# A change to a kernel

A Trainium2 kernel in Tile. Each change is traced through the code before it is run; then its result is given, and at the end why.

## The inputs

The reference program's inputs, by name, type and shape:

~~~text
L0_attn_x: float32 [8, 1024, 256]
L0_attn_Mq: float32 [256, 512]
L0_attn_Mk: float32 [256, 512]
L0_attn_Mv: float32 [256, 256]
L0_ffn_w_gate: float32 [704, 256]
L0_ffn_w_up: float32 [704, 256]
L0_ffn_w_down: float32 [256, 704]
L1_attn_w_qkv: float32 [256, 768]
L1_attn_b_qkv: float32 [768]
L1_attn_g_q: float32 [16]
L1_attn_be_q: float32 [16]
L1_attn_g_k: float32 [16]
L1_attn_be_k: float32 [16]
L1_attn_w_proj: float32 [256, 256]
L1_attn_b_proj: float32 [256]
L1_ffn_W: float32 [256, 256]
L1_ffn_b: float32 [256]
L1_ffn_R: float32 [8, 256]
L1_ffn_A: float32 [8, 16, 256]
L1_ffn_B: float32 [8, 256, 16]
~~~

## The kernel

This version passes the check below.

~~~python
from contextlib import ExitStack, contextmanager
import concourse.bass as bass
import concourse.tile as tile
from concourse import mybir
from concourse.masks import make_identity
from concourse._compat import with_exitstack
F32 = mybir.dt.float32
AF = mybir.ActivationFunctionType
ALU = mybir.AluOpType
AX = mybir.AxisListType
PSUM = bass.MemoryType.PSUM
P = 128
SOON, LAG = 1, 2
class Clock:
    time = 0
class Thread:
    def __init__(self, clock, gen):
        self.clock, self.gen = clock, gen
        self.over = False
        self.advance()
    def advance(self):
        try:
            self.cost = next(self.gen)
        except StopIteration:
            self.over = True
        self.since = self.clock.time
    def ready(self):
        while not self.over:
            if isinstance(self.cost, Streams):
                yield from self.cost.ready()
                if not self.cost.over():
                    return
            elif isinstance(self.cost, tuple):
                yield self
                return
            elif self.clock.time < self.since + self.cost:
                return
            self.advance()
class Streams:
    def __init__(self, clock, gens, width):
        self.clock, self.todo, self.live, self.width = clock, list(gens), [], width
    def over(self):
        self.live = [t for t in self.live if not t.over]
        return not self.todo and not self.live
    def ready(self):
        while not self.over():
            while self.todo and len(self.live) < self.width:
                self.live.append(Thread(self.clock, self.todo.pop(0)))
            for t in self.live:
                yield from t.ready()
            if not any(t.over for t in self.live):
                return
class Side:
    def __init__(self, clock, gen, total, first, last):
        self.thread = Thread(clock, gen)
        self.left = list(total)
        self.plan(first, last)
    def plan(self, first, last, keep=False, ahead=0):
        self.first, self.last, self.keep = first, last, keep
        self.rank = last - ahead
        return self
    def piece(self, thread):
        self.left = [max(0.0, a - c) for a, c in zip(self.left, thread.cost)]
        thread.advance()
def interleave(clock, main, sides, pace=0.0):
    sides = sorted(sides, key=lambda s: s.last)
    urgent = sorted(sides, key=lambda s: s.rank)
    step = -1
    room, later, left = [0.0, 0.0], 0.8, 0.0
    for spent in main:
        clock.time += 1
        if spent is None:
            room = [-1.0, min(0.0, room[1]) + later]
        else:
            step += 1
            room, owed = [], max(-0.7, min(0.0, left))
            for r in range(2):
                need, demand = 0.0, 0.0
                for s in sides:
                    demand += s.left[r]
                    need = max(need, demand / max(1, s.last - step))
                room.append(need)
            room[0] = max(room[0] + pace, 1.5) - spent + owed
            room[1] = max(room[1], 2.0)
            later = 0.4 * room[1]
            room[1] -= later
        def fits(t):
            return not any(c > 0 and c / 2 > r for c, r in zip(t.cost, room))
        for s in urgent:
            while step >= s.first:
                t = next((t for t in s.thread.ready() if fits(t)), None)
                if t is None:
                    break
                room = [r - c for c, r in zip(t.cost, room)]
                s.piece(t)
        if spent is not None:
            left = room[0]
    for s in sides:
        if not s.keep:
            finish(clock, s)
def finish(clock, side):
    while not side.thread.over:
        t = next(side.thread.ready(), None)
        if t is None:
            clock.time += 1
        else:
            side.piece(t)
COSTS = (
    (1.8, 4.8), (66.3, 43.8), (7.0, 4.1), (8.6, 2.8), (16.6, 14.8), (12.0, 4.8), (4.9, 16.4),
    (28.8, 44.8), (0.5, 4.2),
)
@with_exitstack
def transformer_kernel(
    ctx: ExitStack,
    tc: tile.TileContext,
    x_in: bass.AP,
    mq: bass.AP,
    mk: bass.AP,
    mv: bass.AP,
    w_gate: bass.AP,
    w_up: bass.AP,
    w_down: bass.AP,
    w_qkv: bass.AP,
    b_qkv: bass.AP,
    g_q: bass.AP,
    be_q: bass.AP,
    g_k: bass.AP,
    be_k: bass.AP,
    w_proj: bass.AP,
    b_proj: bass.AP,
    ffn_wT: bass.AP,
    ffn_b: bass.AP,
    ffn_rT: bass.AP,
    ffn_aT: bass.AP,
    ffn_bT: bass.AP,
    out: bass.AP,
):
    nc = tc.nc
    B, C, D = x_in.shape
    NT = C // P
    KD = D // P
    H0, K0 = 8, 64
    V0 = D // H0
    NPR = H0 // 2
    FF = w_gate.shape[0]
    BLK = 16
    FCH = [(i * P, min(P, FF - i * P)) for i in range((FF + P - 1) // P)]
    NF = len(FCH)
    HALF = FF // 2
    H1, HD = 16, 16
    NG, HG = 4, 4
    W = HG * HD
    E = ffn_rT.shape[1]
    ER = ffn_aT.shape[1]
    RK = ER // E
    const = ctx.enter_context(tc.tile_pool(name="const", bufs=1))
    work = ctx.enter_context(tc.tile_pool(name="work", bufs=2))
    psum = ctx.enter_context(tc.tile_pool(name="psum", bufs=1, space=PSUM))
    acc_bank = psum.tile([P, 512], F32, name="acc")
    rings, turn = {}, {}
    @contextmanager
    def banks(pairs, singles):
        with tc.tile_pool(name="banks", bufs=1, space=PSUM, reuse_waits="tile") as pool:
            rings["u"] = [pool.tile([P, 2, 512], F32, name=f"pair{i}") for i in range(pairs)]
            rings["m"] = [pool.tile([P, 512], F32, name=f"bank{i}") for i in range(singles)]
            turn.update(u=0, m=singles // 2)
            yield
    clock = Clock()
    turn = {"u": 0, "m": 0}
    def take_bank(ring):
        turn[ring] += 1
        return rings[ring][turn[ring] % len(rings[ring])]
    def psum_u():
        return take_bank("u")
    def psum_m():
        return take_bank("m")
    def flat(t):
        return t.rearrange("p a b -> p (a b)")
    def w_ex(name):
        return work.tile([P, 2, 512], F32, tag="ex", name=name, bufs=4)
    def w3(shape, name):
        return work.tile(shape, F32, tag="w3", name=name, bufs=12)
    def w4(shape, name):
        return work.tile(shape, F32, tag="w4", name=name, bufs=6)
    def w8(shape, name):
        return work.tile(shape, F32, tag="w8", name=name, bufs=4)
    def load_x(b):
        x = work.tile([P, NT, D], F32, tag="x", name=f"x_{b}", bufs=3)
        xv = x_in[b].rearrange("(n p) d -> p n d", p=P)
        for h in range(2):
            s = slice(h * NT // 2, (h + 1) * NT // 2)
            nc.sync.dma_start(out=x[:, s, :], in_=xv[:, s, :])
        return x
    xs = {0: load_x(0)}
    carry = []
    blocks = {}
    ready = {}
    ident = const.tile([P, P], F32, name="ident")
    make_identity(nc, ident)
    neg_half = const.tile([P, 64], F32, name="neg_half")
    nc.vector.memset(neg_half, -0.5)
    order = const.tile([P, E], F32, name="order")
    for e in range(E):
        nc.vector.memset(order[:, e : e + 1], float(E - e))
    def load_kxn(src, name):
        k, n = src.shape
        t = const.tile([P, k // P, n], F32, name=name)
        nc.sync.dma_start(out=t, in_=src.rearrange("(c p) n -> p c n", p=P))
        return t
    mv_sb = load_kxn(mv, "mv_sb")
    mq_sb = load_kxn(mq, "mq_sb")
    mk_sb = load_kxn(mk, "mk_sb")
    def rsqrt(dst, n, step=16):
        for c in range(0, n, step):
            w = min(step, n - c)
            yield 0, 0
            nc.gpsimd.tensor_tensor(
                dst[:, c : c + w], dst[:, c : c + w], neg_half[:, :w], ALU.pow
            )
            if c // step % 2 == 1:
                yield LAG
        yield LAG
    def normalised(dst, x, name):
        yield 0, 1.2
        stats = work.tile([P, 2, 6], F32, tag="ln_stats", name=f"st_{name}", bufs=4)
        mv = work.tile([P, 2, 2], F32, tag="ln_mv", name=f"mv_{name}", bufs=4)
        for i in range(2):
            nc.vector.bn_stats(stats[:, i, :], x[:, i, :])
            nc.vector.bn_aggr(mv[:, i, :], stats[:, i, :])
        rstd = work.tile([P, 2], F32, tag="ln_rstd", name=f"rs_{name}", bufs=4)
        nc.gpsimd.tensor_scalar(rstd, mv[:, :, 1], 1e-5, None, ALU.add)
        nc.gpsimd.tensor_tensor(rstd, rstd, neg_half[:, :2], ALU.pow)
        shift = work.tile([P, 2], F32, tag="ln_shift", name=f"sh_{name}", bufs=4)
        nc.gpsimd.tensor_tensor(shift, mv[:, :, 0], rstd, ALU.mult)
        nc.gpsimd.tensor_scalar(shift, shift, -1.0, None, ALU.mult)
        yield LAG
        yield 0, 0
        for i in range(2):
            nc.scalar.activation(
                dst[:, i, :], x[:, i, :], AF.Identity,
                bias=shift[:, i : i + 1], scale=rstd[:, i : i + 1],
            )
        yield SOON
    def normalised_T(dst, x, name, row=None):
        xn = w3([P, 2, D], f"xn_{name}")
        yield from normalised(xn, x, name)
        yield 0.44, 0
        pt = psum_m().rearrange("p (c t) -> p c t", c=KD)
        for i in range(2):
            for c in range(KD):
                nc.tensor.transpose(
                    pt[:, c, i * P : (i + 1) * P], xn[:, i, c * P : (c + 1) * P], ident
                )
        nc.scalar.copy(dst, pt)
        if row is not None:
            nc.gpsimd.tensor_tensor(x, x, row.unsqueeze(1).to_broadcast([P, 2, D]), ALU.add)
    def layernorm_T(x, name, res, row=None, done=None, width=2):
        xnT = w8([P, KD, C], f"xnT_{name}")
        res["xnT"], res["tiles"] = xnT, 0
        def two(t0):
            while done is not None and done.get("tiles", 0) < t0 + 2:
                yield LAG
            if len(x.shape) == 2:
                part = w3([P, 2, D], f"xp_{name}_{t0}")
                nc.sync.dma_start(
                    out=part,
                    in_=x[t0 * P : (t0 + 2) * P, :].rearrange("(n p) d -> p n d", p=P),
                )
                yield LAG
            else:
                part = x[:, t0 : t0 + 2, :]
            yield from normalised_T(
                xnT[:, :, t0 * P : (t0 + 2) * P], part, f"{name}_{t0}", row
            )
            yield LAG
            res["tiles"] += 2
        yield Streams(clock, [two(t0) for t0 in range(0, NT, 2)], width)
    def fp4(t, n, rows, name, exact=False):
        nb = n // BLK
        T = t[:rows, :n]
        blocks = T.rearrange("p (b k) -> p b k", k=BLK)
        def spread(r):
            return r[:rows, :nb].unsqueeze(2).to_broadcast([rows, nb, BLK])
        def small(tag):
            return work.tile([P, 64], F32, tag=f"q_{tag}", name=f"q_{tag}_{name}", bufs=3)
        yield 0, n / 450
        sc, rec = small("sc"), small("rec")
        m_, s_ = rec[:rows, :nb], sc[:rows, :nb]
        nc.vector.tensor_reduce(s_, blocks, AX.X, ALU.max, apply_absolute_value=True)
        if exact:
            r_ = work.tile([P, 64], F32, tag="q_r", name=f"q_r_{name}", bufs=1)[:rows, :nb]
            nc.vector.tensor_scalar(m_, s_, 1.0 / 6.0, None, ALU.mult)
            nc.vector.scalar_tensor_tensor(r_, m_, -4.0, s_, ALU.mult, ALU.add)
            nc.vector.scalar_tensor_tensor(r_, m_, -2.0, r_, ALU.mult, ALU.add)
            nc.vector.scalar_tensor_tensor(s_, r_, 1.0 / 6.0, m_, ALU.mult, ALU.add)
            nc.vector.tensor_scalar(s_, s_, 1e-12, None, ALU.max)
        else:
            nc.vector.tensor_scalar(s_, s_, 1.0 / 6.0, 1e-12, ALU.mult, ALU.max)
        nc.vector.reciprocal(m_, s_)
        yield 0, n / 700
        c = w3([P, NF * P], f"q_c_{name}")
        K = c[:rows, :n]
        nc.vector.scalar_tensor_tensor(
            blocks, blocks, 1.0 - 2.0**-22, spread(rec), ALU.mult, ALU.mult
        )
        yield SOON
        yield 0, 0
        nc.scalar.activation(K, T, AF.Abs, scale=2.0**22)
        yield SOON
        yield 0, 0
        nc.gpsimd.tensor_scalar(K, K, 1.5 * 2.0**22, None, ALU.max)
        nc.gpsimd.tensor_tensor(T, T, K, ALU.add)
        nc.gpsimd.tensor_tensor(T, T, K, ALU.subtract)
        nc.gpsimd.tensor_tensor(blocks, blocks, spread(sc), ALU.mult)
        yield LAG
    def before_attention0(b, res):
        v = w8([P, NT, D], f"v0_{b}")
        res["v"] = v
        def rest():
            while "xnT" not in res:
                yield LAG
            xnT = res["xnT"]
            for t2 in range(0, NT, 2):
                while res["tiles"] < t2 + 2:
                    yield LAG
                yield 1.7, 0
                pv = psum_m()
                for i in range(2):
                    t = t2 + i
                    for c in range(KD):
                        nc.tensor.matmul(
                            pv[:, i * D : (i + 1) * D],
                            xnT[:, c, t * P : (t + 1) * P],
                            mv_sb[:, c, :],
                            start=(c == 0),
                            stop=(c == KD - 1),
                        )
                nc.scalar.copy(v[:, t2 : t2 + 2, :].rearrange("p t d -> p (t d)"), pv)
            while b == 1 and blocks[0] < NT - 1:
                yield LAG
            for i in range(2):
                yield 1.7, 0
                project0(b, res, 0, i)
        norm = layernorm_T(xs.get(b, x_in[b]), f"a0_{b}", res, width=1 if b == 1 else 2)
        yield Streams(clock, [norm, rest()], 2)
    def project0(b, res, blk, which):
        xnT = res["xnT"]
        w = mk_sb if which else mq_sb
        pp = psum_m()
        ppv = pp.rearrange("p (r t) -> p r t", r=NPR)
        for pr in range(NPR):
            for c in range(KD):
                nc.tensor.matmul(
                    ppv[:, pr, :],
                    w[:, c, pr * P : (pr + 1) * P],
                    xnT[:, c, blk * P : (blk + 1) * P],
                    start=(c == 0),
                    stop=(c == KD - 1),
                )
        dst = w3([P, NPR, P], f"qk0_{b}_{blk}_{which}")
        res[blk, which] = dst
        if which == 0:
            nc.scalar.activation(dst, ppv, AF.Copy, scale=1.0 / float(K0) ** 0.5)
        else:
            nc.scalar.copy(dst, ppv)
            other = w3([P, NPR, P], f"qk0_{b}_{blk}_2")
            res[blk, 2] = other
            for hi in range(2):
                nc.sync.dma_start(
                    out=other[hi * K0 : (hi + 1) * K0], in_=dst[(1 - hi) * K0 : (2 - hi) * K0]
                )
    def attention0(b, res, halves=False):
        x = xs[b]
        v = res["v"]
        N = NT * H0
        exs, zs, vzs = {}, {}, {}
        acc = {}
        def scores(n):
            blk, j = divmod(n, H0)
            q = res[blk, 0]
            s = psum_u()
            for hi in range(2):
                r = slice(hi * K0, (hi + 1) * K0)
                k = res[blk, 1 if j % 2 == hi else 2]
                nc.tensor.matmul(
                    s[:, hi, :],
                    k[r, j // 2, :],
                    q[r, :, :],
                    start=True,
                    stop=True,
                )
            nm = work.tile([P, 1], F32, tag="nm0", name=f"nm0_{b}_{n}", bufs=4)
            nc.vector.tensor_reduce(nm, s, AX.XY, ALU.max, negate=True)
            ex = w_ex(f"ex0_{b}_{n}")
            z = work.tile([P, 1], F32, tag="z0", name=f"z0_{b}_{n}", bufs=4)
            nc.scalar.activation(ex, s, AF.Exp, bias=nm, accum_out=z)
            exs[n], zs[n] = ex, z
        def weights(n):
            j = n % H0
            rz = work.tile([P, 1], F32, tag="rz0", name=f"rz0_{b}_{n}", bufs=4)
            nc.vector.reciprocal(rz, zs.pop(n))
            vz = work.tile([P, H0, V0], F32, tag="vz", name=f"vz_{b}_{n}", bufs=4)
            nc.scalar.activation(vz, v[:, :, j * V0 : (j + 1) * V0], AF.Copy, scale=rz)
            vzs[n] = vz
        def values(n):
            blk, j = divmod(n, H0)
            p, t = divmod(blk, 2)
            if n % (2 * H0) == 0:
                acc[p] = acc_bank.rearrange("p (t h n) -> p t h n", t=2, h=2)
            po, ex, vz = acc[p], exs.pop(n), vzs.pop(n)
            for h in range(H0):
                nc.tensor.matmul(
                    po[(h % 4) * V0 : (h % 4 + 1) * V0, t, h // 4, :],
                    vz[:, h, :],
                    ex[:, h % 2, (h // 2) * P : (h // 2 + 1) * P],
                    start=(j == 0 and h < 4),
                    stop=(j == H0 - 1),
                    skip_group_check=True,
                )
        def finish(p):
            oT = work.tile([P, 512], F32, tag="oT", name=f"oT0_{b}_{p}", bufs=1)
            nc.scalar.copy(oT, acc[p].rearrange("p t h n -> p (t h n)"))
            def rest():
                pt = psum_m()
                for i in range(4):
                    nc.tensor.transpose(
                        pt[:, i * P : (i + 1) * P], oT[:, i * P : (i + 1) * P], ident
                    )
                two = x[:, 2 * p : 2 * p + 2, :].rearrange("p t d -> p (t d)")
                nc.vector.tensor_tensor(two, two, pt, ALU.add)
                ready[b] = 2 * p + 2
            return rest
        def before(n):
            values(n - 2)
            values(n - 1)
            return finish(n // (2 * H0) - 1) if n % (2 * H0) == 0 else None
        rest = None
        for n in range(0, N, 2):
            blk, j = divmod(n, H0)
            blocks[b] = blk
            spent = 0.0
            if n >= 2:
                weights(n - 1)
            scores(n)
            scores(n + 1)
            weights(n)
            if j in (0, 2) and blk + 1 < NT:
                project0(b, res, blk + 1, j // 2)
                spent += 1.7
            if halves:
                clock.time += 1
                yield spent
                spent = 0.0
                clock.time += 1
            else:
                yield None
            if carry:
                carry.pop(0)()
                spent += 0.5
            if rest is not None:
                rest()
                rest = None
                spent += 0.5
            if n >= 2:
                rest = before(n)
            yield spent
        def last():
            weights(N - 1)
            carry.insert(0, before(N))
        carry.append(last)
    wgT = const.tile([P, KD, FF], F32, name="wgT")
    wuT = const.tile([P, KD, FF], F32, name="wuT")
    wdT = const.tile([P, NF, D], F32, name="wdT")
    def prepare_fp4_weights():
        def rows_of(src, dst, nm):
            for i0, i1 in ((0, 2), (2, 4), (4, 5), (5, 6)):
                n = i1 - i0
                r0 = FCH[i0][0]
                rows = FCH[i0][1]
                wq = w4([P, 2 * D], f"{nm}_{i0}")
                nc.sync.dma_start(
                    out=wq[:rows, : n * D].rearrange("p (i d) -> p i d", d=D),
                    in_=src[r0 : r0 + n * rows, :].rearrange("(i p) d -> p i d", p=rows),
                )
                yield from fp4(wq, n * D, rows, f"{nm}_{i0}", exact=True)
                yield 0.44, 0
                pt = psum_m().rearrange("p (c n) -> p c n", c=KD)
                for i in range(n):
                    for c in range(KD):
                        nc.tensor.transpose(
                            pt[:, c, i * P : i * P + rows],
                            wq[:rows, i * D + c * P : i * D + (c + 1) * P],
                            ident[:rows, :rows],
                        )
                nc.scalar.copy(dst[:, :, r0 : r0 + n * rows], pt[:, :, : n * rows])
        def down_rows(i):
            wq = w4([P, NF * P], f"wd_{i}")
            nc.sync.dma_start(out=wq[:, :FF], in_=w_down[i * P : (i + 1) * P, :])
            nc.gpsimd.memset(wq[:, FF:], 0.0)
            yield from fp4(wq, FF, P, f"wd_{i}", exact=True)
            yield from transpose_ff(wdT[:, :, i * P : (i + 1) * P], wq)
        weights_done["fp4"] = False
        parts = [rows_of(w_gate, wgT, "wg"), rows_of(w_up, wuT, "wu"), down_rows(0), down_rows(1)]
        yield Streams(clock, parts, 2)
        weights_done["fp4"] = True
    weights_done = {}
    def transpose_ff(dst, src):
        for f0, f1 in ((0, 4), (4, 6)):
            yield 0.11 * (f1 - f0), 0
            pt = psum_m()
            for f in range(f0, f1):
                nc.tensor.transpose(
                    pt[:, (f - f0) * P : (f - f0 + 1) * P], src[:, f * P : (f + 1) * P], ident
                )
            nc.scalar.copy(
                dst[:, f0:f1, :], pt[:, : (f1 - f0) * P].rearrange("p (f t) -> p f t", t=P)
            )
    def feedforward0(b, done):
        x = xs[b]
        big = w4 if b == 0 else w3
        res = {}
        begun = {"tiles": 0}
        ahead = 3
        done["tiles"] = 0
        def quantised(t2):
            while begun["tiles"] < t2 - ahead or ready.get(b, 0) < t2 + 2:
                yield LAG
            nm = f"{b}_{t2}"
            xq = w3([P, 2, D], f"xq_{nm}")
            yield from normalised(xq, x[:, t2 : t2 + 2, :], f"f0_{nm}")
            xq = xq.rearrange("p i d -> p (i d)")
            yield from fp4(xq, 2 * D, P, f"x_{nm}")
            yield 0.44, 0
            pt = psum_m()
            for i in range(2 * KD):
                nc.tensor.transpose(
                    pt[:, i * P : (i + 1) * P], xq[:, i * P : (i + 1) * P], ident
                )
            xqT = w3([P, 2, KD, P], f"xqT_{nm}")
            nc.scalar.copy(xqT.rearrange("p i c t -> p (i c t)"), pt)
            yield LAG
            res[t2] = xqT
        def product(xqT, i, wT, f):
            s = psum_m()
            for c in range(KD):
                nc.tensor.matmul(
                    s[:, :HALF],
                    xqT[:, i, c, :],
                    wT[:, c, f * HALF : (f + 1) * HALF],
                    start=(c == 0),
                    stop=(c == KD - 1),
                )
            return s[:, :HALF]
        def one(t):
            t2, i = t // 2 * 2, t % 2
            while t2 not in res or begun["tiles"] < t or not weights_done.get("fp4"):
                yield LAG
            nm = f"{b}_{t}"
            xqT = res[t2]
            for f in range(2):
                yield 1.2, 0
                if f == 0:
                    begun["tiles"] += 1
                    h = big([P, NF * P], f"h_{nm}")
                    nc.gpsimd.memset(h[:, FF:], 0.0)
                s = product(xqT, i, wgT, f)
                nc.scalar.activation(h[:, f * HALF : (f + 1) * HALF], s, AF.Silu)
            yield SOON
            for f in range(2):
                yield 1.2, 0.5
                s = product(xqT, i, wuT, f)
                part = h[:, f * HALF : (f + 1) * HALF]
                nc.vector.tensor_tensor(part, part, s, ALU.mult)
            yield from fp4(h, FF, P, f"h_{nm}")
            hT = big([P, NF, P], f"hT_{nm}")
            yield from transpose_ff(hT, h)
            yield LAG
            yield 2.6, 0.4
            po = psum_m()
            for f in range(NF):
                nc.tensor.matmul(
                    po[:, :D], hT[:, f, :], wdT[:, f, :], start=(f == 0), stop=(f == NF - 1)
                )
            nc.vector.tensor_tensor(x[:, t, :], x[:, t, :], po[:, :D], ALU.add)
            done["tiles"] += 1
        tiles = beside([one(t) for t in range(NT)], 3 if b == 0 else 4)
        pairs = beside([quantised(t2) for t2 in range(0, NT, 2)], 2)
        yield Streams(clock, [tiles, pairs], 2)
    wqkv_sb = const.tile([P, KD, 3 * D], F32, name="wqkv_sb")
    wproj_sb = const.tile([P, KD, D], F32, name="wproj_sb")
    bqk_sb = const.tile([P, 2, D], F32, name="bqk_sb")
    bproj_sb = const.tile([P, D], F32, name="bproj_sb")
    bffn_sb = const.tile([P, D], F32, name="bffn_sb")
    bv_sb = const.tile([P, KD], F32, name="bv_sb")
    gb_sb = const.tile([P, 2, 2, HD], F32, name="gb_sb")
    wT_sb = const.tile([P, KD, D], F32, name="wT_sb")
    arT_sb = const.tile([P, KD, ER + E], F32, name="arT_sb")
    bT_sb = const.tile([ER, D], F32, name="bT_sb")
    def load_layer1_weights():
        nc.sync.dma_start(out=wqkv_sb, in_=w_qkv.rearrange("(c p) n -> p c n", p=P))
        nc.sync.dma_start(out=wproj_sb, in_=w_proj.rearrange("(c p) n -> p c n", p=P))
        nc.sync.dma_start(
            out=bqk_sb.rearrange("p s n -> p (s n)"), in_=b_qkv[: 2 * D].partition_broadcast(P)
        )
        nc.sync.dma_start(out=bproj_sb, in_=b_proj.partition_broadcast(P))
        nc.sync.dma_start(out=bffn_sb, in_=ffn_b.partition_broadcast(P))
        nc.sync.dma_start(out=bv_sb, in_=b_qkv[2 * D :].rearrange("(c p) -> p c", p=P))
        for i, (g, be) in enumerate(((g_q, be_q), (g_k, be_k))):
            nc.sync.dma_start(out=gb_sb[:, 0, i, :], in_=g.partition_broadcast(P))
            nc.sync.dma_start(out=gb_sb[:, 1, i, :], in_=be.partition_broadcast(P))
        nc.vector.tensor_scalar(
            gb_sb[:, :, 0, :], gb_sb[:, :, 0, :], float(HD) ** -0.5, None, ALU.mult
        )
        nc.sync.dma_start(out=wT_sb, in_=ffn_wT.rearrange("(c p) n -> p c n", p=P))
        nc.sync.dma_start(out=arT_sb[:, :, :ER], in_=ffn_aT.rearrange("(c p) n -> p c n", p=P))
        nc.sync.dma_start(out=arT_sb[:, :, ER:], in_=ffn_rT.rearrange("(c p) n -> p c n", p=P))
        nc.sync.dma_start(out=bT_sb, in_=ffn_bT)
    def center(t, n, name):
        rows = t.rearrange("p (h d) -> p h d", d=HD)
        mean = work.tile([P, 64], F32, tag="q_sc", name=f"mean_{name}", bufs=3)
        nc.vector.tensor_reduce(mean[:, :n], rows, AX.X, ALU.add)
        nc.vector.tensor_scalar(mean[:, :n], mean[:, :n], 1.0 / HD, None, ALU.mult)
        nc.vector.tensor_tensor(
            rows, rows, mean[:, :n].unsqueeze(2).to_broadcast([P, n, HD]), ALU.subtract
        )
    def prepare_layer1():
        load_layer1_weights()
        for c in range(KD):
            yield 0, 1.2
            center(wqkv_sb[:, c, : 2 * D], 2 * H1, f"w{c}")
        yield 0, 1.2
        center(bqk_sb.rearrange("p s n -> p (s n)"), 2 * H1, "b")
        yield 0.5, 0.6
        pb = psum_m()
        for c in range(KD):
            rows = w4([P, P], f"bv_{c}")
            nc.vector.tensor_scalar(
                rows, ident, 0.0, bv_sb[:, c : c + 1], ALU.mult, ALU.add
            )
            nc.tensor.matmul(
                pb[:, :D], rows, wproj_sb[:, c, :], start=(c == 0), stop=(c == KD - 1)
            )
        nc.vector.tensor_tensor(bproj_sb, bproj_sb, pb[:, :D], ALU.add)
    q_aug = [const.tile([P, NT, HG, 32], F32, name=f"q_aug{i}") for i in range(2)]
    k_aug = const.tile([P, NT, HG, 32], F32, name="k_aug")
    v_aug = [const.tile([P, NT, HG, 20], F32, name=f"v_aug{i}") for i in range(3)]
    def init_pads():
        for t in q_aug:
            nc.gpsimd.memset(t, 0.0)
        for t in (k_aug, *v_aug):
            nc.gpsimd.memset(t, 0.0)
            nc.gpsimd.memset(t[:, :, :, HD : HD + 1], 1.0)
    heads_done = {}
    aug = {"busy": False}
    group_done = {"values": 0}
    group = {}
    def heads_T(dst, src, t4):
        pt = psum_m()
        for i in range(4):
            nc.tensor.transpose(
                pt[:, i * P : (i + 1) * P],
                src[:, t4 + i].rearrange("p h d -> p (h d)"),
                ident,
            )
        nc.scalar.copy(dst[:, t4 * P : (t4 + 4) * P], pt)
    def prepare_group(b, g, res):
        G = b * NG + g
        nm = f"{b}_{g}"
        while "xnT" not in res or group_done["values"] < G - 2:
            yield LAG
        xnT = res["xnT"]
        va, qa = v_aug[G % 3], q_aug[G % 2]
        cols = slice(g * W, (g + 1) * W)
        qk = w4([P, NT, 2, W], f"qk1_{nm}")
        for t2 in range(0, NT, 2):
            while res["tiles"] < t2 + 2:
                yield LAG
            yield 1.3, 0.4
            pq = psum_m()
            pqv = pq[:, : 6 * W].rearrange("p (t s w) -> p t s w", t=2, s=3)
            for i in range(2):
                t = t2 + i
                for c in range(KD):
                    nc.tensor.matmul(
                        pqv[:, i],
                        xnT[:, c, t * P : (t + 1) * P],
                        wqkv_sb[:, c, :].rearrange("p (s n) -> p s n", s=3)[:, :, cols],
                        start=(c == 0),
                        stop=(c == KD - 1),
                    )
            nc.vector.tensor_tensor(
                qk[:, t2 : t2 + 2],
                pqv[:, :, 0:2, :],
                bqk_sb[:, :, cols].unsqueeze(1).to_broadcast([P, 2, 2, W]),
                ALU.add,
            )
            nc.scalar.copy(
                va[:, t2 : t2 + 2, :, :HD],
                pqv[:, :, 2, :].rearrange("p t (h d) -> p t h d", h=HG),
            )
        nr = NT * 2 * HG
        rows = qk.rearrange("p t s (h d) -> p (t s h) d", h=HG)
        var = work.tile([P, nr], F32, tag="var1", name=f"var1_{nm}")
        sq = w4([P, nr, HD], f"sq1_{nm}")
        yield 0, 0
        nc.scalar.activation(sq, rows, AF.Square)
        yield LAG
        yield 0, 1.2
        nc.vector.tensor_reduce(var, sq, AX.X, ALU.add)
        nc.gpsimd.tensor_scalar(var, var, 1.0 / HD, 1e-5, ALU.mult, ALU.add)
        yield from rsqrt(var, nr)
        yield 0, 1.3
        nc.vector.tensor_tensor(
            rows, rows, var.unsqueeze(2).to_broadcast([P, nr, HD]), ALU.mult
        )
        nc.gpsimd.memset(qa[:, :, :, HD : HD + 1], 0.0)
        kT = w4([P, C], f"kT1_{nm}")
        qT = w4([P, C], f"qT1_{nm}")
        for s, dst in ((1, k_aug), (0, qa)):
            part = qk[:, :, s, :].rearrange("p t (h d) -> p t h d", h=HG)
            gain, bias = (
                gb_sb[:, i, s, :].unsqueeze(1).unsqueeze(1).to_broadcast([P, NT, HG, HD])
                for i in range(2)
            )
            while s == 1 and aug["busy"]:
                yield SOON
            aug["busy"] = True
            yield 0, 0
            nc.gpsimd.tensor_tensor(part, part, gain, ALU.mult)
            nc.gpsimd.tensor_tensor(dst[:, :, :, :HD], part, bias, ALU.add)
        yield LAG
        for dst, dT in ((k_aug, kT), (qa, qT)):
            for t4 in range(0, NT, 4):
                if dst is qa and t4 == 0:
                    yield LAG
                yield 0.44, 0
                heads_T(dT, dst, t4)
            if dst is k_aug:
                aug["busy"] = False
        group[G] = (kT, qT)
    def maxima(G):
        kT, qT = group[G]
        qa = q_aug[G % 2]
        mx = work.tile([P, 2, NT, HG], F32, tag="mx1", name=f"mx1_{G}")
        def put(t0):
            nc.vector.tensor_tensor(
                qa[:, t0 : t0 + 4, :, HD : HD + 1].rearrange("p t h o -> p t (h o)"),
                mx[:, 0, t0 : t0 + 4],
                mx[:, 1, t0 : t0 + 4],
                ALU.min,
            )
        for s in range(32):
            t, half, hp = s // 4, s // 2 % 2, s % 2
            pms = []
            for i in range(2):
                h = 2 * hp + i
                r = slice(h * 32, (h + 1) * 32)
                pm = psum_m()
                nc.tensor.matmul(
                    pm,
                    qT[r, t * P : (t + 1) * P],
                    kT[r, half * 512 : (half + 1) * 512],
                    start=True,
                    stop=True,
                )
                pms.append((h, pm))
            for h, pm in pms:
                nc.vector.tensor_reduce(
                    mx[:, half, t, h : h + 1], pm, AX.X, ALU.max, negate=True
                )
            if s % 16 == 15:
                put(s // 16 * 4)
            yield
    def maxima_alone(G):
        while G not in group:
            yield LAG
        for s, _ in enumerate(maxima(G)):
            yield 0.9, 1.4
            if s in (18, 31):
                heads_T(group[G][1], q_aug[G % 2], s // 19 * 4)
    def attention1(b, o):
        exs = {}
        def scores(G, s):
            kT, qT = group[G]
            half, t, i = s // 16, s // 2 % 8, 1 - s % 2
            ex = w_ex(f"ex1_{G}_{s}")
            for k in range(2):
                h = 2 * i + k
                r = slice(h * 32, (h + 1) * 32)
                su = psum_m()
                nc.tensor.matmul(
                    su,
                    kT[r, t * P : (t + 1) * P],
                    qT[r, half * 512 : (half + 1) * 512],
                    start=True,
                    stop=True,
                )
                nc.scalar.activation(ex[:, k, :], su, AF.Exp)
                exs[h] = ex[:, k, :]
        def values(G, half, t, exs):
            va = v_aug[G % 3]
            for h in range(HG):
                nc.tensor.matmul(
                    acc_bank[h * 32 : h * 32 + 20, :],
                    va[:, t, h, :],
                    exs[h],
                    start=(t == 0),
                    stop=(t == NT - 1),
                    skip_group_check=True,
                )
            if t < NT - 1:
                return None
            group_done["values"] += half
            oT = work.tile([P, 512], F32, tag="oT", name=f"oT1_{G}_{half}", bufs=1)
            nc.vector.tensor_copy(oT, acc_bank)
            return G, half, oT
        def give(G, half, oT):
            g = G % NG
            pt = psum_m()
            for i in range(4):
                nc.tensor.transpose(
                    pt[:, i * P : (i + 1) * P], oT[:, i * P : (i + 1) * P], ident
                )
            ptv = pt.rearrange("p (t h d) -> p t h d", t=4, h=HG)
            rs = work.tile([P, 4, HG, 1], F32, tag="rs1", name=f"rs1_{G}_{half}")
            nc.vector.reciprocal(rs, ptv[:, :, :, HD : HD + 1])
            nc.vector.tensor_tensor(
                o[:, half * 4 : half * 4 + 4, g * W : (g + 1) * W].rearrange(
                    "p t (h d) -> p t h d", h=HG
                ),
                ptv[:, :, :, :HD],
                rs.to_broadcast([P, 4, HG, HD]),
                ALU.mult,
            )
        behind, out_of = None, None
        put_off = b > 0
        for g in range(NG):
            G = b * NG + g
            more = G + 1 < B * NG
            nxt = maxima(G + 1) if more else iter(())
            for i in range(16):
                spent = 0.0
                next(nxt, None)
                scores(G, 2 * i)
                if carry:
                    carry.pop(0)()
                    spent += 0.7
                if out_of is not None:
                    give(*out_of)
                    out_of = None
                    spent += 0.5
                if i == 9 and more:
                    heads_T(group[G + 1][1], q_aug[(G + 1) % 2], 0)
                    spent += 0.5
                if i == 2 and put_off:
                    heads_T(group[G][1], q_aug[G % 2], 4)
                    spent += 0.5
                yield spent
                next(nxt, None)
                scores(G, 2 * i + 1)
                yield None
                if behind is not None:
                    out_of = values(*behind)
                behind = (G, i // 8, i % 8, dict(exs))
            next(nxt, None)
            put_off = True
        def last():
            out_of = values(*behind)
            def rest():
                give(*out_of)
                heads_done[b] = True
            carry.insert(0, rest)
        carry.append(last)
    projected_tiles = [{"tiles": 0} for _ in range(B)]
    def project1(b, o):
        x = xs[b]
        done = projected_tiles[b]
        while b not in heads_done:
            yield LAG
        def projected(t2):
            yield 0.44, 0
            pt = psum_m()
            for i in range(2):
                for c in range(KD):
                    nc.tensor.transpose(
                        pt[:, (i * KD + c) * P : (i * KD + c + 1) * P],
                        o[:, t2 + i, c * P : (c + 1) * P],
                        ident,
                    )
            oT = w3([P, 2, KD, P], f"oTTs_{b}_{t2}")
            nc.scalar.copy(oT.rearrange("p t c n -> p (t c n)"), pt)
            yield LAG
            yield 1.7, 0.7
            po = psum_m()
            for i in range(2):
                for c in range(KD):
                    nc.tensor.matmul(
                        po[:, i * D : (i + 1) * D],
                        oT[:, i, c, :],
                        wproj_sb[:, c, :],
                        start=(c == 0),
                        stop=(c == KD - 1),
                    )
            two = x[:, t2 : t2 + 2, :].rearrange("p t d -> p (t d)")
            nc.vector.tensor_tensor(two, two, po, ALU.add)
            done["tiles"] += 2
        yield Streams(clock, [projected(t2) for t2 in range(0, NT, 2)], 2)
    def feedforward1(b):
        yield Streams(clock, [four_tiles(b, t4) for t4 in range(0, NT, 4)], 2)
    def four_tiles(b, t4):
        x = xs[b]
        nm = f"{b}_{t4}"
        T4 = 4
        gh = w3([P, T4, E, RK], f"gh_{nm}")
        G = work.tile([P, T4, E], F32, tag="gate", name=f"gate_{nm}")
        xnTs = {}
        def two(i2):
            t2 = t4 + i2
            while projected_tiles[b]["tiles"] < t2 + 2:
                yield LAG
            xnT = w3([P, KD, 2 * P], f"f1T_{b}_{t2}")
            xnTs[i2] = xnT
            yield from normalised_T(xnT, x[:, t2 : t2 + 2, :], f"f1_{b}_{t2}", bffn_sb)
            yield LAG
            yield 0.9, 0
            pav = psum_m()[:, : 2 * (ER + E)].rearrange("p (t n) -> p t n", t=2)
            for i in range(2):
                for c in range(KD):
                    nc.tensor.matmul(
                        pav[:, i, :],
                        xnT[:, c, i * P : (i + 1) * P],
                        arT_sb[:, c, :],
                        start=(c == 0),
                        stop=(c == KD - 1),
                    )
            nc.scalar.copy(
                gh[:, i2 : i2 + 2].rearrange("p t e r -> p t (e r)"), pav[:, :, :ER]
            )
            nc.scalar.copy(G[:, i2 : i2 + 2, :], pav[:, :, ER:])
        yield Streams(clock, [two(0), two(2)], 2)
        def col(tag):
            return work.tile([P, T4], F32, tag=f"g_{tag}", name=f"g_{tag}_{nm}")
        def table(tag):
            return work.tile([P, T4, E], F32, tag=f"g_{tag}", name=f"g_{tag}_{nm}")
        def spread(t):
            return t.unsqueeze(2).to_broadcast([P, T4, E])
        order_b = order.unsqueeze(1).to_broadcast([P, T4, E])
        m, r = col("m"), col("r")
        yield SOON
        yield 0, 0.3
        nc.vector.tensor_reduce(m, G, AX.X, ALU.max)
        nc.vector.tensor_tensor(G, G, spread(m), ALU.subtract)
        nc.scalar.activation(G, G, AF.Exp)
        yield SOON
        yield 0, 0.4
        nc.vector.tensor_reduce(r, G, AX.X, ALU.add)
        nc.vector.reciprocal(r, r)
        nc.vector.tensor_tensor(G, G, spread(r), ALU.mult)
        def first_largest(dst, src):
            nc.vector.tensor_reduce(m, src, AX.X, ALU.max)
            nc.vector.tensor_tensor(dst, src, spread(m), ALU.is_equal)
            nc.vector.tensor_tensor(dst, dst, order_b, ALU.mult)
            nc.vector.tensor_reduce(m, dst, AX.X, ALU.max)
            nc.vector.tensor_tensor(dst, dst, spread(m), ALU.is_equal)
        k1, k2, rest = table("k1"), table("k2"), table("rest")
        yield 0, 0.7
        first_largest(k1, G)
        yield 0, 0.8
        nc.vector.scalar_tensor_tensor(rest, k1, -2.0, G, ALU.mult, ALU.add)
        first_largest(k2, rest)
        yield 0, 0.7
        nc.vector.tensor_tensor(k1, k1, k2, ALU.add)
        nc.vector.tensor_tensor(G, G, k1, ALU.mult)
        nc.vector.tensor_reduce(r, G, AX.X, ALU.add)
        nc.vector.tensor_scalar(r, r, 1e-6, None, ALU.add)
        nc.vector.reciprocal(r, r)
        nc.vector.tensor_tensor(G, G, spread(r), ALU.mult)
        yield 0, 0.7
        rows = gh.rearrange("p t e r -> p (t e) r")
        nc.vector.tensor_tensor(
            rows,
            rows,
            G.rearrange("p t e -> p (t e)").unsqueeze(2).to_broadcast([P, T4 * E, RK]),
            ALU.mult,
        )
        yield SOON
        yield 0.44, 0
        ghT = w3([P, T4, P], f"ghT_{nm}")
        pt = psum_m()
        for i in range(T4):
            nc.tensor.transpose(
                pt[:ER, i * P : (i + 1) * P], gh[:, i].rearrange("p e r -> p (e r)"), ident
            )
        nc.scalar.copy(ghT[:ER].rearrange("p t n -> p (t n)"), pt[:ER, :])
        yield LAG
        ov = out[b].rearrange("(n p) d -> p n d", p=P)
        for i2 in (0, 2):
            t2 = t4 + i2
            xnT = xnTs[i2]
            yield 2.6, 0.7
            po = psum_m()
            for i in range(2):
                dst = po[:, i * D : (i + 1) * D]
                for c in range(KD):
                    nc.tensor.matmul(
                        dst,
                        xnT[:, c, i * P : (i + 1) * P],
                        wT_sb[:, c, :],
                        start=(c == 0),
                        stop=False,
                    )
                nc.tensor.matmul(dst, ghT[:ER, i2 + i, :], bT_sb, start=False, stop=True)
            two_ = x[:, t2 : t2 + 2, :].rearrange("p t d -> p (t d)")
            nc.vector.tensor_tensor(two_, two_, po, ALU.add)
            nc.sync.dma_start(out=ov[:, t2 : t2 + 2, :], in_=x[:, t2 : t2 + 2, :])
    def run(gen):
        finish(clock, Side(clock, gen, (0, 0), 0, 1))
    def chain(*gens):
        for g in gens:
            yield Streams(clock, [g], 1)
    def beside(gens, width):
        yield Streams(clock, gens, width)
    def side(gen, parts, first, last):
        total = [sum(p[r] for p in parts) for r in range(2)]
        return Side(clock, gen, total, first, last)
    C_LN, C_FF0, C_PREP, C_PROJ, C_FFN1, C_PRE0, C_WEIGHTS, C_MAX, C_LAYER1 = COSTS
    pre = [dict() for _ in range(B)]
    nrm = [dict() for _ in range(B)]
    os_ = {}
    def main_of(b):
        n, x, done = nrm[b], xs[b], {}
        f = feedforward0(b, done)
        ln = layernorm_T(x, f"a1_{b}", n, bproj_sb, done)
        g = prepare_group(b, 0, n)
        parts = [side(f, [C_FF0], 0, 0), side(ln, [C_LN], 0, 0), side(g, [C_PREP], 0, 0)]
        if b == 0:
            parts.append(side(maxima_alone(0), [C_MAX], 0, 0))
            parts.append(side(prepare_group(0, 1, n), [C_PREP], 0, 0))
        return parts
    def plan(parts, first, *lasts, keep=False):
        return [
            p.plan(first, last, keep, ahead=20 * (i > 0))
            for i, (p, last) in enumerate(zip(parts, lasts))
        ]
    with banks(2, 3):
        run(before_attention0(0, pre[0]))
        init_pads()
        xs[1] = load_x(1)
        main = main_of(0)
        interleave(
            clock,
            attention0(0, pre[0], halves=True),
            [
                side(prepare_fp4_weights(), [C_WEIGHTS], 0, 24),
                side(prepare_layer1(), [C_LAYER1], 0, 40),
                side(before_attention0(1, pre[1]), [C_PRE0], 0, 28),
                *plan(main, 14, 74, keep=True),
            ],
            0.425,
        )
        xs[2] = load_x(2)
        ahead = main_of(1)
        interleave(
            clock,
            attention0(1, pre[1], halves=True),
            [*plan(main, 0, 14, 20, 32, 57, 60), *plan(ahead, 40, 150, keep=True)],
            0.425,
        )
        main = ahead
    for b in range(B):
        last = b == B - 1
        if 0 < b < B - 1:
            if b + 1 not in xs:
                xs[b + 1] = load_x(b + 1)
            main = main_of(b + 1)
            with banks(2, 3):
                interleave(
                    clock,
                    attention0(b + 1, pre[b + 1]),
                    [
                        side(project1(b - 1, os_[b - 1]), [C_PROJ], 0, 12),
                        *plan(main, 8, 84, keep=True),
                    ],
                    0.85,
                )
        os_[b] = w8([P, NT, D], f"o1_{b}")
        sides = [
            side(prepare_group(b, 2, nrm[b]), [C_PREP], 0, 12),
            side(prepare_group(b, 3, nrm[b]), [C_PREP], 17, 28),
        ]
        if last:
            sides.append(side(project1(b - 1, os_[b - 1]), [C_PROJ], 0, 16))
        else:
            group1 = prepare_group(b + 1, 1, nrm[b + 1])
            sides += [*plan(main, 0, 32, 40, 46), side(group1, [C_PREP], 48, 60)]
        if b > 0:
            sides.append(side(feedforward1(b - 1), [C_FFN1], 0, 62))
        if b + 2 < B:
            sides.append(side(before_attention0(b + 2, pre[b + 2]), [C_PRE0], 30, 58))
        with banks(0, 7):
            interleave(clock, attention1(b, os_[b]), sides)
            if last:
                while carry:
                    carry.pop(0)()
                run(chain(project1(b, os_[b]), feedforward1(b)))
def kernel(
    L0_attn_x, L0_attn_Mq, L0_attn_Mk, L0_attn_Mv, L0_ffn_w_gate, L0_ffn_w_up, L0_ffn_w_down,
    L1_attn_w_qkv, L1_attn_b_qkv, L1_attn_g_q, L1_attn_be_q, L1_attn_g_k, L1_attn_be_k,
    L1_attn_w_proj, L1_attn_b_proj, L1_ffn_W, L1_ffn_b, L1_ffn_R, L1_ffn_A, L1_ffn_B,
):
    import numpy as np
    import concourse.bacc as bacc
    from concourse.bass_utils import run_bass_kernel_spmd
    A, Bw = np.asarray(L1_ffn_A), np.asarray(L1_ffn_B)
    e, rk, d = A.shape
    ins = {
        "x": L0_attn_x, "mq": L0_attn_Mq, "mk": L0_attn_Mk, "mv": L0_attn_Mv,
        "w_gate": L0_ffn_w_gate, "w_up": L0_ffn_w_up, "w_down": L0_ffn_w_down,
        "w_qkv": L1_attn_w_qkv, "b_qkv": L1_attn_b_qkv,
        "g_q": L1_attn_g_q, "be_q": L1_attn_be_q, "g_k": L1_attn_g_k, "be_k": L1_attn_be_k,
        "w_proj": L1_attn_w_proj, "b_proj": L1_attn_b_proj,
        "ffn_wT": np.asarray(L1_ffn_W).T, "ffn_b": L1_ffn_b, "ffn_rT": np.asarray(L1_ffn_R).T,
        "ffn_aT": A.reshape(e * rk, d).T,
        "ffn_bT": Bw.transpose(0, 2, 1).reshape(e * rk, d),
    }
    nc = bacc.Bacc("TRN2", target_bir_lowering=False, num_devices=1)
    arrays, args = {}, []
    for name, a in ins.items():
        a = np.ascontiguousarray(a)
        arrays[f"in_{name}_dram"] = a
        args.append(
            nc.dram_tensor(
                f"in_{name}_dram", a.shape, mybir.dt.from_np(a.dtype), kind="ExternalInput"
            ).ap()
        )
    shape = np.asarray(L0_attn_x).shape
    args.append(nc.dram_tensor("out_0_dram", shape, F32, kind="ExternalOutput").ap())
    with tile.TileContext(nc) as tc:
        with tc.manual_schedule():
            transformer_kernel(tc, *args)
    r = run_bass_kernel_spmd(nc, [arrays], core_ids=[0])
    return r.results[0]["out_0_dram"]
~~~

## The check

Each version is built for the chip and then run in the instruction-level simulator with its race detector on. The run must end, and the outputs must be finite and agree with the reference within bounds. A version can fail by a data race, a semaphore race, a deadlock, NaN or inf, wrong values, a read of memory that it has not written, or a refusal by the build. The simulator fills memory that was never written with NaN and refuses most reads of bytes that still belong to an earlier tile. Tile gives a tile its slot at its first write; tiles of one tag take their slots in the order in which the code first writes them, while other ready work may be reordered; a deadlock over slots is found when the kernel is built.

## Change 1, to the kernel above

~~~diff
--- before.py
+++ after.py
@@ -178,8 +178,10 @@
         return t.rearrange("p a b -> p (a b)")
     def w_ex(name):
         return work.tile([P, 2, 512], F32, tag="ex", name=name, bufs=4)
+    def w2(shape, name):
+        return work.tile(shape, F32, tag="w2", name=name, bufs=9)
     def w3(shape, name):
-        return work.tile(shape, F32, tag="w3", name=name, bufs=12)
+        return work.tile(shape, F32, tag="w3", name=name, bufs=6)
     def w4(shape, name):
         return work.tile(shape, F32, tag="w4", name=name, bufs=6)
     def w8(shape, name):
@@ -242,7 +244,7 @@
             )
         yield SOON
     def normalised_T(dst, x, name, row=None):
-        xn = w3([P, 2, D], f"xn_{name}")
+        xn = w2([P, 2, D], f"xn_{name}")
         yield from normalised(xn, x, name)
         yield 0.44, 0
         pt = psum_m().rearrange("p (c t) -> p c t", c=KD)
@@ -261,7 +263,7 @@
             while done is not None and done.get("tiles", 0) < t0 + 2:
                 yield LAG
             if len(x.shape) == 2:
-                part = w3([P, 2, D], f"xp_{name}_{t0}")
+                part = w2([P, 2, D], f"xp_{name}_{t0}")
                 nc.sync.dma_start(
                     out=part,
                     in_=x[t0 * P : (t0 + 2) * P, :].rearrange("(n p) d -> p n d", p=P),
@@ -298,7 +300,7 @@
             nc.vector.tensor_scalar(s_, s_, 1.0 / 6.0, 1e-12, ALU.mult, ALU.max)
         nc.vector.reciprocal(m_, s_)
         yield 0, n / 700
-        c = w3([P, NF * P], f"q_c_{name}")
+        c = w3([P, NF * P], f"q_c_{name}") if n > 512 else w2([P, 512], f"q_c_{name}")
         K = c[:rows, :n]
         nc.vector.scalar_tensor_tensor(
             blocks, blocks, 1.0 - 2.0**-22, spread(rec), ALU.mult, ALU.mult
@@ -312,7 +314,7 @@
         nc.gpsimd.tensor_tensor(T, T, K, ALU.add)
         nc.gpsimd.tensor_tensor(T, T, K, ALU.subtract)
         nc.gpsimd.tensor_tensor(blocks, blocks, spread(sc), ALU.mult)
-        yield LAG
+        yield LAG + SOON
     def before_attention0(b, res):
         v = w8([P, NT, D], f"v0_{b}")
         res["v"] = v
@@ -357,13 +359,13 @@
                     start=(c == 0),
                     stop=(c == KD - 1),
                 )
-        dst = w3([P, NPR, P], f"qk0_{b}_{blk}_{which}")
+        dst = w2([P, NPR, P], f"qk0_{b}_{blk}_{which}")
         res[blk, which] = dst
         if which == 0:
             nc.scalar.activation(dst, ppv, AF.Copy, scale=1.0 / float(K0) ** 0.5)
         else:
             nc.scalar.copy(dst, ppv)
-            other = w3([P, NPR, P], f"qk0_{b}_{blk}_2")
+            other = w2([P, NPR, P], f"qk0_{b}_{blk}_2")
             res[blk, 2] = other
             for hi in range(2):
                 nc.sync.dma_start(
@@ -526,7 +528,7 @@
             while begun["tiles"] < t2 - ahead or ready.get(b, 0) < t2 + 2:
                 yield LAG
             nm = f"{b}_{t2}"
-            xq = w3([P, 2, D], f"xq_{nm}")
+            xq = w2([P, 2, D], f"xq_{nm}")
             yield from normalised(xq, x[:, t2 : t2 + 2, :], f"f0_{nm}")
             xq = xq.rearrange("p i d -> p (i d)")
             yield from fp4(xq, 2 * D, P, f"x_{nm}")
@@ -536,7 +538,7 @@
                 nc.tensor.transpose(
                     pt[:, i * P : (i + 1) * P], xq[:, i * P : (i + 1) * P], ident
                 )
-            xqT = w3([P, 2, KD, P], f"xqT_{nm}")
+            xqT = w2([P, 2, KD, P], f"xqT_{nm}")
             nc.scalar.copy(xqT.rearrange("p i c t -> p (i c t)"), pt)
             yield LAG
             res[t2] = xqT
@@ -887,7 +889,7 @@
                         o[:, t2 + i, c * P : (c + 1) * P],
                         ident,
                     )
-            oT = w3([P, 2, KD, P], f"oTTs_{b}_{t2}")
+            oT = w2([P, 2, KD, P], f"oTTs_{b}_{t2}")
             nc.scalar.copy(oT.rearrange("p t c n -> p (t c n)"), pt)
             yield LAG
             yield 1.7, 0.7
@@ -911,14 +913,14 @@
         x = xs[b]
         nm = f"{b}_{t4}"
         T4 = 4
-        gh = w3([P, T4, E, RK], f"gh_{nm}")
+        gh = w2([P, T4, E, RK], f"gh_{nm}")
         G = work.tile([P, T4, E], F32, tag="gate", name=f"gate_{nm}")
         xnTs = {}
         def two(i2):
             t2 = t4 + i2
             while projected_tiles[b]["tiles"] < t2 + 2:
                 yield LAG
-            xnT = w3([P, KD, 2 * P], f"f1T_{b}_{t2}")
+            xnT = w2([P, KD, 2 * P], f"f1T_{b}_{t2}")
             xnTs[i2] = xnT
             yield from normalised_T(xnT, x[:, t2 : t2 + 2, :], f"f1_{b}_{t2}", bffn_sb)
             yield LAG
@@ -985,7 +987,7 @@
         )
         yield SOON
         yield 0.44, 0
-        ghT = w3([P, T4, P], f"ghT_{nm}")
+        ghT = w2([P, T4, P], f"ghT_{nm}")
         pt = psum_m()
         for i in range(T4):
             nc.tensor.transpose(
~~~

### Trace

1. The diff, hunk by hunk:
 - Helper hunk: new tag "w2" with 9 slots; tag "w3" goes from 12 slots to 6.
 - `normalised_T`: `xn` moves to w2.
 - `layernorm_T`: `xp` moves to w2.
 - `fp4`: `q_c` goes to w3 if n > 512, else to w2 as [P, 512].
 - End of `fp4`: `yield LAG` becomes `yield LAG + SOON`, 3 clock ticks instead of 2.
 - `project0`: q, k and `other` move to w2.
 - `quantised`: `xq` and `xqT` move to w2.
 - `projected`: `oT` moves to w2.
 - `four_tiles`: `gh`, `f1T` and `ghT` move to w2.
 No PSUM bank, hand-written semaphore or engine instruction changes.

2. Does the space grow? With D = 256 and NF = 6 (the `(5, 6)` loop and `f1 = 6`), the old w3 slot was NF*P = 768 floats, 3072 bytes per partition. Old: 12 * 3072 = 36864 bytes. New: 9 * 2048 + 6 * 3072 = 18432 + 18432 = 36864. The totals are equal if every w2 tile is at most 512 floats, which the next step checks.

3. w2 shapes. [P, 2, D] is 512. [P, NPR, P] is 4 * 128 = 512. [P, 2, KD, P] is 2 * 2 * 128 = 512. [P, KD, 2 * P] is 512. `ghT` [P, 4, P] is 512. `gh` is 4 * ER, and ER is at most 128 because `bT_sb` is `[ER, D]` and `pt[:ER, ...]` uses ER partitions, so it is at most 512. Still in w3: `q_c` for n = FF, and `h` and `hT` for b > 0 through `big`, all 768. The sum of step 2 stands.

4. Does `K = c[:rows, :n]` fit the [P, 512] `q_c`? Row groups call `fp4` with n * D = 512 for (0, 2) and 256 for (4, 5); `quantised` passes 2 * D = 512. `n > 512` is false for all of these. `down_rows` and `h` pass FF, which lies above 5 * 128 = 640 and gets 768. No access leaves its tile. The first write of `c` is still `nc.scalar.activation(K, T, AF.Abs, ...)`, over the whole of K, and GpSimd reads only K. Nothing unwritten is read.

5. Does a new name hide an old one? `w2` is a new closure, defined before any generator runs. `c` inside `fp4` is local. `rows` and `n` are plain integers there. No clash.

6. The extra tick. `ready` tests `self.clock.time < self.since + self.cost`; 3 is an int, not a tuple or Streams, so it takes the waiting branch. `finish` raises `clock.time` when nothing is ready, so no Python loop stalls. The data written by the GpSimd multiply is read later by transposes, and Tile orders that through the tile. The change alters issue order only.

7. Can the delay make trace-time state late? `kT, qT = group[G]` in `maxima` would fail if the group were missing. In `attention1`, `maxima(G + 1)` for the next sequence's group 0 starts at step 48, and its part is planned with last 46, after feedforward at 32 and layernorm at 40. Each tile of `one(t)` gains one tick, and a counted step has two ticks. Eight tiles run up to four wide, so the chain gains about two or three ticks, one or two steps. `need` grows as the deadline nears and pulls work in. The margin is thin but seems enough; it is not fully computable by hand.

8. w3, the 6 slots. For b > 0, `h` lives from its memset of the columns past FF to the last piece of `transpose_ff`, `q_c` from Abs to subtract, and `hT` from its first copy to the down product. Each tile holds at most two at once. Width 4 allows 8 on paper, above 6. Are four tiles ever that deep together? Each tile costs about 1.2 * 4 + 0.44 + 0.22 + 2.6 = 8.06 of PE room. Room is at least 1.5 a step, and a piece is allowed if half its cost fits. `Streams.ready` offers threads oldest first, so older tiles finish before younger ones advance. `q_c` spans only two zero-cost pieces one tick apart, so it rarely coincides across tiles. A typical peak is three or four `h` plus one or two others, 5 to 6. For b = 0, `big` is w4, so w3 holds only `q_c` of FF width: three tiles, or two weight streams, well under 6.

9. w2, the 9 slots, in `attention0`. Block blk keeps q, k and `other`, 3 tiles, until its last scores. The next three are written at j = 0 and j = 2, so 6 are live for about half of a block. In the first phase a block is 8 steps and `ready[0]` rises by 2 every 16, so feedforward pairs come one at a time: one `xq`, then `q_c`, then `xqT`. `before_attention0(1)` has layernorm width 1, one `xn`; `xs[1]` is loaded beforehand, so `xp` is unused. Weight rows add up to two brief `q_c`. The paper worst case is 6 + 2 + 1 + 2 = 11, but `q_c` lives for about one tick and 6 holds only for part of each block. Around 8 to 9 is the expected peak.

10. w2 for `attention0` with project1: 6 plus two `oT`, 8, over the first 12 steps. `quantised` from step 8 waits on `ready` for two finished blocks, so it does not overlap heavily. This fits.

11. w2 in `attention1`: no q/k/`other` at the start; three appear late, from `project0(b + 2, ...)` with first = 30. feedforward0 holds `xqT` for two or three pairs, because `begun["tiles"] < t2 - ahead` gates them, plus `xq` and, beside it, `q_c`. feedforward1 holds up to four `f1T`, two `gh`, plus `xn` and `ghT`. feedforward0 is planned by step 32 while feedforward1 is ranked last with deadline 62, so the groups are mostly displaced in time. Late: 4 + 2 + 1 + 3 = 10 is conceivable if both `four_tiles` threads stay abreast; oldest-first service lets one lead.

12. What would an excess do? The new tile's first write waits for a slot. If the freeing reads depend on work behind that write, the build finds a deadlock. If they are only queued on other engines, the write merely waits. The old pool held both classes in 12; there are now 15 tiles in the same bytes, though a class cannot borrow from the other. This risk stays open.

13. PSUM and races. Each piece takes its bank and evacuates it within the piece, and the delayed yield lies between pieces, so no bank is held across it. The Trainium skill warns that two engines must not meet in one bank and quadrant; Tile's tracking of those accesses is unchanged. Slot reuse in w2 is ordered by Tile's releases, including the DMA into `other`.

14. Weighing: shapes, bytes, first writes and ordering all close. The riskiest new access is the first write of a w2 tile while six q/k/`other` tiles are live; it is eased by `ready.get(b, 0) < t2 + 2`, which spaces the pairs. The residual fault would be a slot deadlock, possible rather than certain. A pass is forecast.

Verdict before the run: it passes the check (chance of passing: 66 in 100).

### Result

The version passed the check. It also gave the right result on a Trainium2 chip.

## Why change 1 passed

A near version deadlocked:

~~~text
DeadlockException: Deadlock detected!
Tile xn_a1_2_2_9360 (needed by I-9403, InstActivation from kernel.py::239) is waiting for a slot of tag 'w3' of pool 'work' (bufs=12); all of that tag's slots are held by f1T_0_0_8420, f1T_0_2_8422, f1T_0_4_8436, f1T_0_6_8438, ghT_0_0_9180, gh_0_4_8418, hT_2_4_9276, h_2_5_8748, h_2_6_9302, h_2_7_9376, xqT_2_4_8311, xqT_2_6_8799.
If the tiles on a line above must be live at the same time, raise bufs= for their tag or give some of them another tag.
  line 1138, in kernel: with tile.TileContext(nc) as tc:
~~~

From that version to this one (the hunks that bear on the fault; 6 others are left out):

~~~diff
--- before.py
+++ after.py
@@ -179,6 +179,8 @@
     def w_ex(name):
         return work.tile([P, 2, 512], F32, tag="ex", name=name, bufs=4)
+    def w2(shape, name):
+        return work.tile(shape, F32, tag="w2", name=name, bufs=9)
     def w3(shape, name):
-        return work.tile(shape, F32, tag="w3", name=name, bufs=12)
+        return work.tile(shape, F32, tag="w3", name=name, bufs=6)
     def w4(shape, name):
         return work.tile(shape, F32, tag="w4", name=name, bufs=6)
@@ -243,5 +245,5 @@
         yield SOON
     def normalised_T(dst, x, name, row=None):
-        xn = w3([P, 2, D], f"xn_{name}")
+        xn = w2([P, 2, D], f"xn_{name}")
         yield from normalised(xn, x, name)
         yield 0.44, 0
@@ -537,5 +539,5 @@
                     pt[:, i * P : (i + 1) * P], xq[:, i * P : (i + 1) * P], ident
                 )
-            xqT = w3([P, 2, KD, P], f"xqT_{nm}")
+            xqT = w2([P, 2, KD, P], f"xqT_{nm}")
             nc.scalar.copy(xqT.rearrange("p i c t -> p (i c t)"), pt)
             yield LAG
@@ -912,5 +914,5 @@
         nm = f"{b}_{t4}"
         T4 = 4
-        gh = w3([P, T4, E, RK], f"gh_{nm}")
+        gh = w2([P, T4, E, RK], f"gh_{nm}")
         G = work.tile([P, T4, E], F32, tag="gate", name=f"gate_{nm}")
         xnTs = {}
@@ -919,5 +921,5 @@
             while projected_tiles[b]["tiles"] < t2 + 2:
                 yield LAG
-            xnT = w3([P, KD, 2 * P], f"f1T_{b}_{t2}")
+            xnT = w2([P, KD, 2 * P], f"f1T_{b}_{t2}")
             xnTs[i2] = xnT
             yield from normalised_T(xnT, x[:, t2 : t2 + 2, :], f"f1_{b}_{t2}", bffn_sb)
@@ -986,5 +988,5 @@
         yield SOON
         yield 0.44, 0
-        ghT = w3([P, T4, P], f"ghT_{nm}")
+        ghT = w2([P, T4, P], f"ghT_{nm}")
         pt = psum_m()
         for i in range(T4):
~~~

The near run broke in `attention1(1)`, where the sides include `feedforward1(0)`, `feedforward0(2)` and the next layernorm. The near version, with one `w3` tag of 12 slots, deadlocked there. `xn_a1_2_2`, first written by the ACT instruction I-9403, found all 12 slots held: four `f1T_0_*`, `gh_0_4`, `ghT_0_0`, `xqT_2_4`, `xqT_2_6`, `hT_2_4`, `h_2_5`, `h_2_6` and `h_2_7`.

The new tags split that list into 8 `w2` tiles and 4 `w3` tiles. `xn = w2([P, 2, D], f"xn_{name}")` then takes the ninth of 9 `w2` slots, and the four wide tiles leave 2 of 6 `w3` slots for a `q_c` and an `hT`. Wide tiles can no longer take the slot that `xn` needs. The bytes stay 36864.

The deciding rule, from the message and the check's text, is that a tile takes its slot at its first write and the build fails when every holder waits in turn. Which holder's release closes the cycle is not named; likely its last readers are issued behind the blocked write. The hunks shown between the two versions leave `yield LAG + SOON` alone, so the near version likely had it. The passing kernel had 12 shared slots too; its shorter `yield LAG` likely gave another issue order.

The trace in hindsight. Step 14 put the risk in the wrong place, `six q/k/`other` tiles`; the near run broke in `attention1`, with none of those among the holders. Steps 11 and 12 came nearest.

Step 8: "Room is at least 1.5 a step" is false: 1.5 is the floor before `- spent + owed`, and uncounted ticks set -1.0. "older tiles finish before younger ones advance" is false: `hT_2_4`, `h_2_5`, `h_2_6` and `h_2_7` were live together.

Step 9: "worst case is 6 + 2 + 1 + 2 = 11" is for the first phase; the a1 layernorm, up to two `xn`, runs in `attention0(1)`, which the step does not count.

Step 11: "mostly displaced in time" is false: six feedforward1 tiles stood beside six of feedforward0. It also left out `xn_a1`.

Steps 7, 8, 9 and 10 rested on estimates; the pass settles them, and step 12's doubt, for this build.

To carry over. When one slot tag is split in two, count each class's live tiles where several interleaved generators overlap, including the next phase's layernorm tile; here the near run's list gives 8 plus the blocked `xn` against 9.
